# A change to a kernel

A Trainium2 kernel in raw Bass. Each change is traced through the code before it is run; then its result is given, and at the end why.

## The inputs

The reference program's inputs, by name, type and shape:

~~~text
x: float32 [1, 128, 256]
ctx_768: float32 [1, 12544, 192]
L0_xattn_Wq: float32 [256, 256]
L0_xattn_bq: float32 [256]
L0_xattn_Wk: float32 [192, 256]
L0_xattn_bk: float32 [256]
L0_xattn_Wv: float32 [192, 256]
L0_xattn_bv: float32 [256]
L0_xattn_W1: float32 [256, 512]
L0_xattn_b1: float32 [512]
L0_xattn_W2: float32 [512, 256]
L0_xattn_b2: float32 [256]
L0_attn_c_attn_w: float32 [256, 768]
L0_attn_c_attn_b: float32 [768]
L0_attn_c_proj_w: float32 [256, 256]
L0_attn_c_proj_b: float32 [256]
L0_ffn_Wg: float32 [256, 8]
L0_ffn_bg: float32 [8]
L0_ffn_W1: float32 [8, 256, 1024]
L0_ffn_b1: float32 [8, 1024]
L0_ffn_W2: float32 [8, 1024, 256]
L0_ffn_b2: float32 [8, 256]
L1_xattn_Wq: float32 [256, 1024]
L1_xattn_Wk: float32 [192, 1024]
L1_xattn_Wv: float32 [192, 1024]
L1_xattn_Wo: float32 [1024, 256]
L1_xattn_bo: float32 [256]
L1_attn_W: float32 [256, 256]
L1_ffn_router_kernel_DE: float32 [256, 8]
L1_ffn_kernel_gating_EDF: float32 [8, 256, 512]
L1_ffn_kernel_up_EDF: float32 [8, 256, 512]
L1_ffn_kernel_down_EFD: float32 [8, 512, 256]
~~~

## The kernel

This version passes the check below. Parts that the changes do not touch are left out, as marked.

~~~python
from contextlib import ExitStack
import numpy as np
import concourse.bass as bass
from concourse import mybir
F32 = mybir.dt.float32
F16 = mybir.dt.float16
ALU = mybir.AluOpType
ACT = mybir.ActivationFunctionType
AX = mybir.AxisListType
P = 128
EPS = 1e-5
H = 16
VS = 32.0
EXP_SHIFT = 8 * 0.6931471805599453
ONES16 = float(np.array([0x3C003C00], np.uint32).view(np.float32)[0])
class Settle:
    def __init__(self, engine, sem):
        self.engine, self.sem, self.n = engine, sem, 0
    def __call__(self, ins):
        self.n += 1
        ins.then_inc(self.sem, 1)
        self.engine.wait_ge(self.sem, self.n)
def bc(ap, axis, shape):
    return ap.unsqueeze(axis).to_broadcast(shape)
def by_rows(region, a, n):
    return region[:, 0:a * n].rearrange("p (a n) -> p a n", a=a)
def perceiver_kernel(nc, d, out):
    _, N_TOK, D = d["x"].shape
    _, M, C = d["ctx_768"].shape
    NE = d["L0_ffn_Wg"].shape[1]
    F0 = d["L0_ffn_W1"].shape[2]
    F1 = d["L1_ffn_kernel_gating_EDF"].shape[2]
    assert N_TOK == P and D == 2 * P and C == 192 and M % P == 0
    NT = M // P
    CH = 7
    NCH = NT // CH
    assert NT % CH == 0
    CW = CH * C
    MAXC = 448
    MAXB = 2
    BLK = MAXC * MAXB
    NMAX = M // BLK
    assert NMAX * BLK == M
    DIRECT = (2, 5, 8, 11)
    COPIED = tuple(s for s in range(NMAX) if s not in DIRECT)
    CB = C - P
    HI_ROW, LO_ROW, K_C = 64, 96, 97
    NF, NF1 = F0 // P, F1 // P
    CLEN = CH * P
    with ExitStack() as ctx:
        def sb(name, shape, dt):
            return ctx.enter_context(nc.sbuf_tensor(name, shape, dt))
        def sem(name):
            return ctx.enter_context(nc.semaphore(name))
        ctxT_a_hi = sb("ctxT_a_hi", [P, M], F16)
        ctxT_a_lo = sb("ctxT_a_lo", [P, M], F16)
        ctxT_b = sb("ctxT_b", [P, M], F16)
        ctxT_c = sb("ctxT_c", [P, M], F16)
        q_all = sb("q_all", [P, 5, H * P], F16)
        q_a_hi, q_a_lo, q_b, q_c, q_m = (q_all[:, n, :] for n in range(5))
        q_s = q_a_lo
        keys = q_b.rearrange("p (n b j k) -> p n b j k", n=2, b=2, j=2)
        k_both, k_hi = keys[:, 0], keys[:, 1]
        scratch = q_all[:, :, :].rearrange("p a b -> p (a b)").bitcast(F32)
        p16 = sb("p16", [P, 4, 8 * P], F16)
# ... lines 66 to 73 left out
        bias_rows = tail[0:8, 784:784 + D]
        wv16 = sb("wv16", [P, 4, 1024], F16)
        v16 = sb("v16", [P, 2 * 8 * 130], F16)
        W = sb("W", [P, 9744], F32)
# ... lines 78 to 91 left out
        ps = ctx.enter_context(nc.psum_tensor("ps", [P, 8, 512], F32))
# ... lines 93 to 97 left out
        COLS_IN, TAIL_IN, GATE_IN = 6 * 16, 14 * 16, 16 * 16
        PROJ_IN = (3 * 16, 6 * 16)
        REST_IN = (5 * 16, 8 * 16)
        def exp0_in(e):
            return 32 * (e // 3 + 1)
        def exp1_in(e):
            return (96, 96, 64)[e % 3] + 48 * (e // 3 + 1)
# ... lines 105 to 111 left out
        ln_var, ln_rstd, ln_xn, ln_turned, ln_made = (
            sem(n) for n in ("ln_var", "ln_rstd", "ln_xn", "ln_turned", "ln_made"))
# ... lines 114 to 117 left out
        max_scored, max_reduced, max_copied, max_merged, shift_made, shift_turned, rows_made = (
            sem(n) for n in ("max_scored", "max_reduced", "max_copied", "max_merged", "shift_made",
                             "shift_turned", "rows_made"))
        keys_summed, keys_hi0, keys_hi1, keys_low, keys_beside = (
            sem(n) for n in ("keys_summed", "keys_hi0", "keys_hi1", "keys_low", "keys_beside"))
        values_summed, values_hi, values_made = (sem(n) for n in ("values_summed", "values_hi", "values_made"))
        scored, exped, low_made, weighed, att_made = (
# ... lines 125 to 127 left out
        step_pe, step_act, step_dve = sem("step_pe"), sem("step_act"), sem("step_dve")
        gate_in, gate_exped, gate_made, gate_pr = (sem(n) for n in ("gate_in", "gate_exped", "gate_made", "gate_pr"))
        x_made = sem("x_made")
        hid_summed, hid_made, hid_act, exp_summed, exp_added = (
            sem(n) for n in ("hid_summed", "hid_made", "hid_act", "exp_summed", "exp_added"))
        q_rows_blank = sem("q_rows_blank")
        CL, row = {}, 0
        for name, n in (("L0_xattn_bq", 2), ("L0_xattn_bk", 2), ("L0_xattn_bv", 2), ("L0_xattn_b1", 4),
# ... lines 136 to 138 left out
        BR = {name: n for n, name in enumerate(("L0_xattn_b2", "L0_attn_c_attn_b", "L0_attn_c_proj_b",
                                                "L1_xattn_bo", "L0_ffn_bg"))}
        def col(name, i):
            return cols[:, CL[name] + i:CL[name] + i + 1]
        def row_select(name):
            return ident[0:8, BR[name]:BR[name] + 1].to_broadcast([8, P])
# ... lines 145 to 148 left out
        L0.wq, L0.wk, L0.wkT, L0.wv = W[:, 0:512], W[:, 512:1024], W[:, 1024:1536], W[:, 1536:2048]
        L0.project, L0.v_tiles, L0.split, L0.inner = True, 4, 4, 256
        L0.rows = W[0:1, 0:1024]
        L0.banks, L0.wk_banks = ((5, 6, 7),), (5,)
        L0.s_banks = (0, 1, 2, 3, 6)
        L1.n, L1.dh, L1.hp, L1.mask, L1.scale = 1, 64, 2, head64, 0.125
        L1.wq, L1.wk, L1.wkT = W[:, 0:2048], W[:, 2048:4096], W[:, 4096:6144]
        L1.wv, L1.wo = stage[:, 0:2048], stage[:, 2048:4096]
        L1.project, L1.v_tiles, L1.split, L1.inner = False, 2, 8, 1024
        L1.rows = stage[0:1, 0:1024]
        L1.banks, L1.wk_banks = ((2, 3, 4), (5, 6, 7)), (0, 1)
        L1.s_banks = (0, 1, 2, 3)
        for L in (L0, L1):
            L.vw = 2 * L.dh + 2
            L.per_bank = 512 // L.vw if L.dh == 64 else 8
            L.gw = 8 * L.dh
            L.nI = L.inner // P
            L.nf = L.nI * (L.hp // 4 if L.hp > 4 else 1)
            L.kmax = K_C if L.project else CB
        L0.wkT0, L1.wkT0 = 0, 1
        L0.q0, L1.q0 = 0, L0.nI
        L0.f0, L1.f0 = 0, L0.nf
        FOLDED = (L0.nf, L0.nf + L1.nf)
        v_whole = v16[:, 544:544 + 1024].bitcast(F32).rearrange("p (t h c) -> p t h c", t=4, h=4)
        W1_OFF, W2_OFF, CA_OFF = 2048, 3072, 4096
        def wview(off, a, b):
            return W[:, off:off + a * b].rearrange("p (a b) -> p a b", a=a)
        def v_tile(L, n):
            w = L.split * L.vw
            b = n % L.v_tiles
            return v16[:, b * w:(b + 1) * w].rearrange("p (h c) -> p h c", h=L.split)
        qT = p16[:, 0, 0:2 * P].bitcast(F32)
        def spread_of(L):
            return p16[:, 1:3, :].rearrange("p a b -> p (a b)").bitcast(F32)[:, 0:L.hp * P].rearrange(
                "p (h q) -> p h q", h=L.hp)
# ... lines 184 to 187 left out
        N_DIRECT, N_COPIED = len(DIRECT), len(COPIED)
# ... lines 189 to 193 left out
        def max_left(L, turn):
            if turn < 0:
                return None
            kind, h, s = max_turns[turn]
            if kind == "rows":
                return rows_made, 4 * L.n + h + 1
            if s in DIRECT:
                return max_reduced, L.n * H * N_DIRECT + h * N_DIRECT + DIRECT.index(s) + 1
            return max_copied, L.n * H * N_COPIED + h * N_COPIED + COPIED.index(s) + 1
        def last_max_turn(half):
            return max(i for i in range(len(max_turns)) if i % 4 == half)
        def units_of(L):
            units = []
            for g in range(2):
                for t in range(NT):
                    units += [(g, t, 0), (g, t, 1)]
                    if g == 0 and t == 3:
                        units += [("rows", 0, 0), ("rows", 1, 0)]
            return units
        UNITS = units_of(L0)
        PLACE = {u: i for i, u in enumerate(UNITS)}
        def n_scored(L, g, t, j):
            return L.n * 4 * NT + (g * NT + t) * 2 + j + 1
        def n_exped(L, g, t, j):
            return n_scored(L, g, t, j)
        def n_low(L, g, t, j):
            i = g * NT + t
            return i + 1 if L.project else 2 * NT + 2 * i + j + 1
        def n_weighed(L, g, t):
            return L.n * 2 * NT + g * NT + t + 1
        def unit_left(L, i):
            nb = len(L.s_banks)
            if i < nb:
                return max_left(L, last_max_turn(L.s_banks[i] // MAXB))
            u = UNITS[i - nb]
            if u[0] == "rows":
                return rows_made, 4 * L.n + 2 + u[1] + 1
            if L.project and u[2] == 1:
                return exped, n_exped(L, *u)
            return low_made, n_low(L, *u)
        def s_bank(L, i):
            return L.s_banks[i % len(L.s_banks)]
        V_BANK, O_BANK, K_BANK = 4, 5, 7
        KW = 2 * P
        def out_cols(L, h):
            o = (h % L.per_bank) * L.vw
            return ps[:, O_BANK + h // L.per_bank, o:o + L.vw]
        def p_split(L, part, b, j):
            o = (2 * part + b) * L.split * P + j * 512
            return p16_flat[:, o:o + 512]
# ... lines 244 to 261 left out
        HI_BANK, B_BANK, LO_BANK = (0, 1), (2, 3), 4
        g_pr, g_w = small[:, 240:248], small[:, 248:256]
        PE_AT, PE_HID, PE_FFN, PE_QK, PE_V, PE_SC, PE_PT, PE_AV, PE_AT2, PE_PR = range(1, 11)
        PE_WT, PE_B2, PE_AT3, PE_WO, PE_VS, PE_VT, PE_VY = range(11, 18)
        A_VTOK, A_EXP, A_PT, A_AT2, A_WT, A_AT3, A_VEXP, A_VT = range(1, 9)
        D_AT, D_HID, D_SPREAD, D_CENTRED, D_PT, D_ATT, D_VCEN, D_VROWS = range(1, 9)
        def sync(sp):
            def load_blocks(s, region, src):
                a, n = src.shape[0] // P, src.shape[1]
                sp.dma_start(by_rows(region, a, n), src.rearrange("(a p) n -> p a n", p=P)).then_inc(s, 16)
            def load_split(s, region, src):
                n = src.shape[1]
                sp.dma_start(region[:, 0:n], src[0:P, :]).then_inc(s, 16)
                sp.dma_start(region[0:CB, n:2 * n], src[P:C, :]).then_inc(s, 16)
            ctx_dram = d["ctx_768"][0].rearrange("(p t) c -> p (t c)", p=P)
            def load_chunk(c):
                if c >= 3:
                    sp.wait_ge(ctx_split, c - 2)
                sp.dma_start(ctx32[c % 3], ctx_dram[:, c * CW:(c + 1) * CW]).then_inc(ld_ctx[c % 3], 16)
# ... lines 281 to 312 left out
            def load_expert0(e):
                region = EXPERT0[e % 3]
                load_blocks(ld_exp[e % 3], region[:, 0:2048], d["L0_ffn_W1"][e])
                load_blocks(ld_exp[e % 3], region[:, 2048:4096], d["L0_ffn_W2"][e])
# ... lines 317 to 320 left out
            for e in range(1, NE + 1):
                if e + 2 < NE:
                    sp.wait_ge(exp_summed, e)
                    load_expert0(e + 2)
                elif e + 2 == NE:
                    sp.wait_ge(exp_summed, e)
                    load_blocks(ld_w, L1.wq, d["L1_xattn_Wq"])
                    load_split(ld_w, L1.wk, d["L1_xattn_Wk"])
                elif e + 1 == NE:
                    sp.wait_ge(exp_summed, e)
                    load_split(ld_w2, L1.wv, d["L1_xattn_Wv"])
                    load_blocks(ld_w2, L1.wo, d["L1_xattn_Wo"])
            def load_expert1(e):
                region = EXPERT1[e % 3]
                load_blocks(ld_exp[e % 3], region[:, 0:1024], d["L1_ffn_kernel_gating_EDF"][e])
                load_blocks(ld_exp[e % 3], region[:, 1024:2048], d["L1_ffn_kernel_up_EDF"][e])
                load_blocks(ld_exp[e % 3], region[:, 2048:3072], d["L1_ffn_kernel_down_EFD"][e])
# ... lines 338 to 342 left out
            for e in range(1, NE + 1):
                if e + 2 < NE:
                    sp.wait_ge(exp_summed, NE + e)
                    load_expert1(e + 2)
            sp.wait_ge(exp_added, 2 * NE)
            sp.dma_start(out[0], x[:, :]).then_inc(st_out, 16)
            sp.wait_ge(st_out, 16)
        def gpsimd(pool):
            settle = Settle(pool, pool_own)
            def rsqrt_var(k):
                rstd = small[:, 8:9]
                pool.wait_ge(ln_var, k + 1)
                pool.tensor_tensor(rstd, rstd, minus_half[:, :], ALU.pow).then_inc(ln_rstd, 1)
            def split_weights(w, n, off):
                top, rest = w[:, 0:n], w[0:CB, n:2 * n]
                cs = slice(off, off + n)
                settle(pool.tensor_scalar(top, top, VS, None, ALU.mult))
                settle(pool.tensor_copy(wv16[:, 0, cs], top))
                settle(pool.tensor_tensor(wv16[:, 1, cs], top, wv16[:, 0, cs], ALU.subtract))
                settle(pool.tensor_scalar(rest, rest, VS, None, ALU.mult))
                settle(pool.tensor_copy(wv16[0:CB, 2, cs], rest))
                settle(pool.tensor_tensor(wv16[0:CB, 3, cs], rest, wv16[0:CB, 2, cs], ALU.subtract))
                settle(pool.tensor_copy(wv16[CB:P, 2, cs], rest))
            def split_wv(L):
                pool.wait_ge(ld_w2, REST_IN[L.n])
                split_weights(L.wv, L.inner, 0)
                if L.project:
                    pool.wait_ge(fold_done, FOLDED[0])
                    split_weights(L.wk, L.inner, L.inner)
                    pool.wait_ge(cols_made, 1)
                    bk = CL["L0_xattn_bk"]
                    settle(pool.tensor_scalar(bk_scaled, cols[:, bk:bk + 2], VS, None, ALU.mult))
                for b in range(L.v_tiles):
                    v4 = v_tile(L, b)
                    pool.memset(v4[:, :, L.dh:L.dh + 1], 1.0)
                    last = pool.memset(v4[:, :, L.dh + 1:L.dh + 2], 0.0)
                if L.project:
                    settle(pool.memset(v_whole, 0.0))
                    last = pool.memset(v_whole[:, :, :, L.dh:L.dh + 1], 1.0)
                last.then_inc(wv_made, 1)
            pool.memset(ident[:, :], 0.0)
            pool.memset(causal[:, :], 0.0)
# ... lines 385 to 391 left out
                               pattern=[[-1, P]], channel_multiplier=1)
            pool.affine_select(out=head16[:, :], in_=head16[:, :], compare_op=ALU.is_ge, fill=0.0, base=0,
                               pattern=[[-16, 8]], channel_multiplier=1)
            settle(pool.affine_select(out=head64[:, :], in_=head64[:, :], compare_op=ALU.is_ge, fill=0.0, base=0,
                                      pattern=[[-64, 2]], channel_multiplier=1))
            pool.affine_select(out=head16[:, :], in_=head16[:, :], compare_op=ALU.is_ge, fill=0.0, base=15,
                               pattern=[[16, 8]], channel_multiplier=-1)
            pool.affine_select(out=head64[:, :], in_=head64[:, :], compare_op=ALU.is_ge, fill=0.0, base=63,
                               pattern=[[64, 2]], channel_multiplier=-1)
            pool.affine_select(out=lower[:, :, :], in_=lower[:, :, :], compare_op=ALU.is_ge, fill=0.0, base=-1,
                               pattern=[[1, NE], [-1, NE]], channel_multiplier=0).then_inc(constants, 1)
            pool.wait_ge(constants, 1)
            for t in (q_c, q_m):
                pool.memset(t[CB:P, :].bitcast(F32), 0.0)
            pool.memset(ctxT_c[CB:P, :].bitcast(F32), ONES16)
            pool.memset(k_hi[CB:P], VS).then_inc(rows_blank, 1)
            pool.wait_ge(rows_blank, 1)
            rsqrt_var(0)
            split_wv(L0)
            for m in range(NT):
                pool.wait_ge(keys_summed, m + 1)
                if m >= 2:
                    g, t = (m - 2) // (NT // 2), (m - 2) % (NT // 2) * 2 + 1
                    pool.wait_ge(scored, n_scored(L0, g, t, 1))
                pool.wait_ge(keys_hi0, m + 1)
                settle(pool.tensor_copy(k_hi[0:CB, m % 2, 0, :], k_both[0:CB, m % 2, 0, :]))
                pool.wait_ge(keys_hi1, m + 1)
                pool.tensor_copy(k_hi[0:CB, m % 2, 1, :], k_both[CB:P, m % 2, 1, :]).then_inc(keys_beside, 1)
                pool.wait_ge(keys_beside, m + 1)
            rsqrt_var(1)
            rsqrt_var(2)
            rsqrt_var(3)
            split_wv(L1)
            rsqrt_var(4)
            rsqrt_var(5)
        def tensor(pe):
            def mm(out_, lhsT, rhs, start, stop, **kw):
                return pe.matmul(out_, lhsT, rhs, start=start, stop=stop, **kw)
            def turn_xn(k, bank):
                pe.wait_ge(ln_xn, k + 1)
                pe.transpose(ps[:, bank, 0:P], xn[:, 0:P], ident[:, :])
                pe.transpose(ps[:, bank, P:2 * P], xn[:, P:2 * P], ident[:, :]).then_inc(ln_turned, 1)
            def turn_chunk(c):
                c16 = ctx16[c % 4]
                hi, b, lo = (ps[:, n, :].bitcast(F16) for n in (HI_BANK[c % 2], B_BANK[c % 2], LO_BANK))
                pe.wait_ge(ctx_split, c + 1)
                if c >= 2:
# ... lines 439 to 443 left out
                for t in range(CH):
                    s = slice(t * P, (t + 1) * P)
                    pe.transpose(b[0:CB, s], c16[:, t, P:C], ident16[:, :])
                    ins = pe.transpose(b[CB:P, s], c16[:, t, C + P:2 * C], ident16[:, :])
                ins.then_inc(b_turned, 1)
                if c >= 1:
# ... lines 450 to 453 left out
            def turn_wk(L, n):
                wkA, wkB = L.wk[:, 0:L.inner], L.wk[0:CB, L.inner:2 * L.inner]
                bank = L.wk_banks[n % len(L.wk_banks)]
                if n >= len(L.wk_banks):
                    pe.wait_ge(wkT_made, L.wkT0 + n - len(L.wk_banks) + 1)
                for j in range(2):
                    i = 2 * n + j
                    pe.transpose(ps[:, bank, j * C:j * C + P], wkA[:, i * P:(i + 1) * P], ident[:, :])
                    ins = pe.transpose(ps[:, bank, j * C + P:(j + 1) * C], wkB[:, i * P:(i + 1) * P],
                                       ident[0:CB, 0:CB])
                ins.then_inc(wk_turned, 1)
            def project_q(L, i):
                wq = by_rows(L.wq, 2, L.inner)
                bank = L.banks[0][2]
                if i:
                    pe.wait_ge(q_scaled, L.q0 + i)
                if L is L0 and i:
                    pe.wait_ge(fold_done, L.f0 + i * L.nf // L.nI)
                mm(ps[:, bank, 0:P], wq[:, 0, i * P:(i + 1) * P], xnT[:, 0, :], True, False)
                mm(ps[:, bank, 0:P], wq[:, 1, i * P:(i + 1) * P], xnT[:, 1, :], False, True).then_inc(q_projected, 1)
            def fold(L, n):
                per = L.nf // L.nI
                i, j = n // per, n % per * 4
                nh = min(4, L.hp)
                w = nh * P
                wkT = by_rows(L.wkT, L.nI, 256)
                bank_a, bank_b, bank_c = L.banks[n % len(L.banks)]
                pe.wait_ge(spread_made, L.q0 + i + 1)
                if n >= len(L.banks):
                    pe.wait_ge(fold_done, L.f0 + n - len(L.banks) + 1)
                rhs = spread_of(L)[:, j:j + nh, :]
                mm(ps[:, bank_a, 0:w], wkT[:, i, 0:P], rhs, True, True)
                ins = mm(ps[:, bank_b, 0:w], wkT[:, i, P:256], rhs, True, True)
                if L is L0:
                    ins = mm(ps[0:1, bank_c, 0:w], col("L0_xattn_bk", i), rhs, True, True)
                ins.then_inc(fold_summed, 1)
            def turn_shift(L, g, k, bank):
                pe.wait_ge(shift_made, 2 * L.n + g + 1)
                for j in range(4):
                    n = 8 * g + 4 * k + j
                    ins = pe.transpose(ps[0:1, bank, j * P:(j + 1) * P], mx_all[:, n:n + 1], ident[:, :])
                ins.then_inc(shift_turned, 1)
            def score_maxima(L):
                for turn, (kind, h, s) in enumerate(max_turns):
                    half = turn % 4
                    if left := max_left(L, turn - 4):
                        pe.wait_ge(*left)
                    if kind == "rows":
                        turn_shift(L, 0, h, MAXB * half)
                        continue
                    hs = slice(h * P, (h + 1) * P)
                    for b in range(MAXB):
                        ks = slice((s * MAXB + b) * MAXC, (s * MAXB + b + 1) * MAXC)
                        o = ps[:, half * MAXB + b, 0:MAXC]
                        mm(o, q_a_hi[:, hs], ctxT_a_hi[:, ks], True, False)
                        ins = mm(o, q_m[0:L.kmax, hs], ctxT_c[0:L.kmax, ks], False, True)
                    ins.then_inc(max_scored, 1)
            def project_keys(m):
                g, first = m // (NT // 2), m % (NT // 2) * KW
                ks = slice(first, first + KW)
                ws = slice(L0.inner + g * P, L0.inner + (g + 1) * P)
                if m:
                    pe.wait_ge(keys_low, m)
                o = ps[:, K_BANK, 0:KW]
                mm(o, wv16[:, 0, ws], ctxT_a_hi[:, ks], True, False)
                mm(o, wv16[:, 1, ws], ctxT_a_hi[:, ks], False, False)
                mm(o, wv16[:, 0, ws], ctxT_a_lo[:, ks], False, False)
                mm(o, wv16[:, 2, ws], ctxT_b[:, ks], False, False)
                mm(o, wv16[0:CB, 3, ws], ctxT_c[0:CB, ks], False, True).then_inc(keys_summed, 1)
            def value_products(o, ks, vs):
                mm(o, ctxT_a_hi[:, ks], wv16[:, 0, vs], True, False)
                mm(o, ctxT_a_hi[:, ks], wv16[:, 1, vs], False, False)
                mm(o, ctxT_a_lo[:, ks], wv16[:, 0, vs], False, False)
                mm(o, ctxT_b[:, ks], wv16[:, 2, vs], False, False)
                return mm(o, ctxT_c[0:CB, ks], wv16[0:CB, 3, vs], False, True)
            def project_values(m):
                g = m // (NT // 2)
                vs = slice(g * L0.gw, (g + 1) * L0.gw)
                if m:
                    pe.wait_ge(values_made, m)
                for u in range(2):
                    t = m % (NT // 2) * 2 + u
                    ins = value_products(ps[:, V_BANK, u * L0.gw:(u + 1) * L0.gw], slice(t * P, (t + 1) * P), vs)
                ins.then_inc(values_summed, 1)
            def score(L, g, t, j):
                i = PLACE[g, t, j]
                bank = s_bank(L, i)
                pe.wait_ge(*unit_left(L, i))
                qs = slice(g * 1024 + j * 512, g * 1024 + (j + 1) * 512)
                ks = slice(t * P, (t + 1) * P)
                if L.project:
                    m = (g * NT + t) // 2
                    own = slice(t % 2 * P, (t % 2 + 1) * P)
                    pe.wait_ge(keys_low, m + 1)
                    pe.wait_ge(keys_beside, m + 1)
                    mm(ps[:, bank, :], k_both[:, m % 2, j, own], q_s[:, qs], True, False)
                    ins = mm(ps[:, bank, :], k_hi[0:K_C, m % 2, j, own], q_c[0:K_C, qs], False, True)
                else:
                    mm(ps[:, bank, :], ctxT_a_hi[:, ks], q_a_hi[:, qs], True, False)
                    mm(ps[:, bank, :], ctxT_a_hi[:, ks], q_a_lo[:, qs], False, False)
                    mm(ps[:, bank, :], ctxT_a_lo[:, ks], q_a_hi[:, qs], False, False)
                    mm(ps[:, bank, :], ctxT_b[:, ks], q_b[:, qs], False, False)
                    ins = mm(ps[:, bank, :], ctxT_c[0:K_C, ks], q_c[0:K_C, qs], False, True)
                ins.then_inc(scored, 1)
            def weigh_values(L, g, t):
                last, b = t == NT - 1, t % 2
                if L.project:
                    pe.wait_ge(exped, n_exped(L, g, t, 1))
                    pe.wait_ge(values_made, (g * NT + t) // 2 + 1)
                    pe.wait_ge(low_made, n_low(L, g, t, 0))
                else:
                    pe.wait_ge(exped, n_exped(L, g, t, 1))
                    pe.wait_ge(values_made, NT + g * NT + t + 1)
                    pe.wait_ge(low_made, n_low(L, g, t, 1))
                if t == 0 and g:
                    pe.wait_ge(att_made, 2 * L.n + g)
                v4 = v_tile(L, g * NT + t)
                kw = dict(skip_group_check=True)
                for h in range(L.split):
                    o = out_cols(L, h)
                    first = t == 0 and h % L.per_bank == 0
                    hh = slice(h % 4 * P, (h % 4 + 1) * P)
                    mm(o, p_split(L, 0, b, h // 4)[:, hh], v4[:, h, :], first, False, **kw)
                    ins = mm(o[:, 0:L.dh + 2], p_split(L, 1, b, h // 4)[:, hh], v4[:, h, 0:L.dh + 2], False, last, **kw)
                for i in range(8 - L.split):
                    ins = mm(ps[32 * i:32 * (i + 1), O_BANK, 256:256 + P], v_whole[:, (g * NT + t) % 4, i, :],
                             p_whole[b][:, i * P:(i + 1) * P], False, last, **kw)
                ins.then_inc(weighed, 1)
            def attend(L):
                score_maxima(L)
                pe.wait_ge(wv_made, L.n + 1)
                for half in (V_BANK // MAXB, 3):
                    pe.wait_ge(*max_left(L, last_max_turn(half)))
                if L.project:
                    project_keys(0)
                    project_values(0)
                for g in range(2):
                    pe.wait_ge(rows_made, 4 * L.n + 2 * g + 2)
                    for t in range(NT + 1):
                        m = (g * NT + t) // 2
                        if t < NT:
                            if L.project:
                                if t % 2 == 0 and m + 1 < NT:
                                    project_keys(m + 1)
                            else:
                                if g or t:
                                    pe.wait_ge(values_made, NT + g * NT + t)
                                value_products(ps[:, V_BANK, 0:L.gw], slice(t * P, (t + 1) * P),
                                               slice(g * L.gw, (g + 1) * L.gw)).then_inc(values_summed, 1)
                            for j in range(2):
                                score(L, g, t, j)
                        if g == 0 and t == 3:
                            for k in range(2):
                                i = PLACE["rows", k, 0]
                                pe.wait_ge(*unit_left(L, i))
                                turn_shift(L, 1, k, s_bank(L, i))
                        if t:
                            weigh_values(L, g, t - 1)
                        if L.project and t % 2 == 0 and t < NT and m + 1 < NT:
                            project_values(m + 1)
                    if L.project:
                        pe.wait_ge(outT_made, g + 1)
                        pe.transpose(ps[:, O_BANK, 384:384 + P], att[:, 512:512 + P], ident[:, :]).then_inc(outT_turned, 1)
# ... lines 617 to 711 left out
            def down0(e):
                b = e % 2
                w2 = by_rows(EXPERT0[e % 3][:, 2048:4096], NF, D)
                pe.wait_ge(hid_made, 2 * (e + 1))
                if e >= 2:
                    pe.wait_ge(exp_added, e - 1)
                for f in range(NF):
                    ins = mm(ps[:, 6 + b, 0:D], hT2[b][:, f, :], w2[:, f, :], f == 0, f == NF - 1)
                ins.then_inc(exp_summed, 1)
            for e in range(NE + 1):
                if e < NE:
                    hidden0(e)
                else:
                    pe.wait_ge(ld_w, PROJ_IN[1])
                    for n in range(L1.nI // 2):
                        turn_wk(L1, n)
                if e:
                    down0(e - 1)
            turn_xn(3, 2)
            pe.wait_ge(wkT_made, 5)
            pe.wait_ge(ln_made, 4)
            for i in range(L1.nI):
                project_q(L1, i)
                fold(L1, i)
            pe.wait_ge(fold_done, FOLDED[1])
            attend(L1)
            wo = by_rows(L1.wo, 8, D)
            pe.wait_ge(att_made, 4)
            for i in range(8):
                ins = pe.transpose(ps[:, 1 + i // 4, (i % 4) * P:(i % 4 + 1) * P], att[:, i * P:(i + 1) * P], ident[:, :])
            ins.then_inc(step_pe, 1)
            pe.wait_ge(step_act, A_AT3)
            for a in range(8):
                mm(ps[:, 3, 0:D], attT1[:, a, :], wo[:, a, :], a == 0, False)
            mm(ps[:, 3, 0:D], row_select("L1_xattn_bo"), bias_rows, False, True).then_inc(step_pe, 1)
            turn_xn(4, 0)
            pe.wait_ge(ln_made, 5)
            for a in range(2):
                ins = mm(ps[:, 1, 0:P], xnT[:, a, :], xnT[:, a, :], a == 0, a == 1)
            ins.then_inc(step_pe, 1)
            wsum, vac = small[:, 20:22], small[:, 18:19]
# ... lines 753 to 766 left out
            def hidden1(e):
                b = e % 2
                region = EXPERT1[e % 3]
                pe.wait_ge(ld_exp[e % 3], exp1_in(e))
                if e >= 2:
                    pe.wait_ge(hid_made, 2 * NE + e - 1)
                for o, w in ((ps[:, 2 + 2 * b, :], by_rows(region[:, 0:1024], 2, F1)),
                             (ps[:, 3 + 2 * b, :], by_rows(region[:, 1024:2048], 2, F1))):
                    for f in range(NF1):
                        for a in range(2):
                            ins = mm(o[:, f * P:(f + 1) * P], w[:, a, f * P:(f + 1) * P], xnT[:, a, :], a == 0, a == 1)
                    ins.then_inc(hid_summed, 1)
            def down1(e):
                b = e % 2
                wdn = by_rows(EXPERT1[e % 3][:, 2048:3072], NF1, D)
                pe.wait_ge(hid_made, 2 * NE + e + 1)
                if e >= 2:
                    pe.wait_ge(exp_added, NE + e - 1)
                for f in range(NF1):
                    ins = mm(ps[:, 6 + b, 0:D], fuse[b][:, f, :], wdn[:, f, :], f == 0, f == NF1 - 1)
                ins.then_inc(exp_summed, 1)
            for e in range(NE + 1):
                if e < NE:
# ... lines 790 to 792 left out
        def scalar(act):
            def exp(out_, in_, scale=1.0):
                return act.activation(out_, in_, ACT.Exp, scale=scale)
            def copy_xnT(k, bank):
                act.wait_ge(ln_turned, k + 1)
                act.copy(xnT[:, :, :], ps[:, bank, 0:2 * P].rearrange("p (a b) -> p a b", a=2)).then_inc(ln_made, 1)
            def cast_chunk(c):
                act.wait_ge(ld_ctx[c % 3], 16 * (c // 3 + 1))
                if c >= 4:
                    act.wait_ge(lo_turned, c - 3)
                act.copy(ctx16[c % 4][:, :, 0:C],
                         ctx32[c % 3].rearrange("p (t c) -> p t c", t=CH)).then_inc(ctx_hi_cast, 1)
            def copy_wkT(L, n):
                wkT = by_rows(L.wkT, L.nI, 256)
                bank = L.wk_banks[n % len(L.wk_banks)]
                act.wait_ge(wk_turned, L.wkT0 + n + 1)
                src = ps[:, bank, 0:2 * C].rearrange("p (j c) -> p j c", j=2)
                act.copy(wkT[:, 2 * n:2 * n + 2, 0:C], src)
                act.copy(wkT[:, 2 * n:2 * n + 2, C:256], src[:, :, P:C]).then_inc(wkT_made, 1)
            def fold_out(L, n):
                w = min(4, L.hp) * P
                s = slice(n * w, (n + 1) * w)
                bank_a, bank_b, _ = L.banks[n % len(L.banks)]
                act.wait_ge(fold_summed, L.f0 + n + 1)
                act.copy(q_a_hi[:, s], ps[:, bank_a, 0:w])
                if L.project:
                    act.copy(q_m[0:CB, s], ps[0:CB, bank_b, 0:w]).then_inc(fold_hi, 1)
                else:
                    act.copy(q_b[:, s], ps[:, bank_b, 0:w]).then_inc(fold_hi, 1)
# ... lines 822 to 834 left out
            def bias_keys(m):
                g = m // (NT // 2)
                act.wait_ge(keys_summed, m + 1)
                if m >= 2:
                    gr, t = (m - 2) // (NT // 2), (m - 2) % (NT // 2) * 2 + 1
                    act.wait_ge(scored, n_scored(L0, gr, t, 1))
                act.activation(k_both[0:CB, m % 2, 0, :], ps[0:CB, K_BANK, 0:KW], ACT.Identity,
                               bias=bk_scaled[0:CB, g:g + 1]).then_inc(keys_hi0, 1)
            def attend(L):
                act.wait_ge(fold_done, FOLDED[L.n])
                copy_maxima(L)
                act.wait_ge(max_merged, (L.n + 1) * H * (N_COPIED - 1))
                scale = 1.0 / VS if L.project else 1.0
                if L.project:
                    bias_keys(0)
                for g in range(2):
                    for t in range(NT):
                        b, m = t % 2, (g * NT + t) // 2
                        if L.project and t % 2 == 0 and m + 1 < NT:
                            bias_keys(m + 1)
                        for j in range(2):
                            bank = s_bank(L, PLACE[g, t, j])
                            act.wait_ge(scored, n_scored(L, g, t, j))
                            if g or t >= 2:
                                gp, tp = (g, t - 2) if t >= 2 else (g - 1, NT - 2 + t)
                                act.wait_ge(weighed, n_weighed(L, gp, tp))
                            if L.project and j == 1:
                                exp(p_whole[b], ps[:, bank, :], scale).then_inc(exped, 1)
                            else:
                                exp(p_split(L, 0, b, j), ps[:, bank, :], scale)
                                exp(ps[:, bank, :], ps[:, bank, :], scale).then_inc(exped, 1)
            def copy_attT(n, dst, bank, value):
                nb = -(-n // 4)
                w = min(n, 4) * P
                act.wait_ge(step_pe, value)
                return act.copy(dst.rearrange("p (b i) q -> p b (i q)", b=nb), ps[:, bank:bank + nb, 0:w])
            def gate(k, second):
                act.wait_ge(gate_pr, 1 if k == 0 else 2)
                exp(g_pr, g_pr).then_inc(gate_exped, 1)
                if second:
                    act.wait_ge(gate_pr, 3)
                    exp(g_pr, g_pr).then_inc(gate_exped, 1)
# ... lines 877 to 904 left out
            def gelu0(e):
                b = e % 2
                for k in range(NF // 4):
                    act.wait_ge(hid_summed, 2 * e + k + 1)
                    if e >= 2:
                        act.wait_ge(exp_summed, e - 1)
                    for j in range(4):
                        f = 4 * k + j
                        ins = act.activation(hT2[b][:, f, :], ps[:, 2 + 2 * b + k, j * P:(j + 1) * P],
                                             ACT.Gelu_apprx_tanh, bias=col("L0_ffn_b1", e * NF + f))
                    ins.then_inc(hid_made, 1)
            for e in range(NE):
                gelu0(e)
            for n in range(L1.nI // 2):
                copy_wkT(L1, n)
            copy_xnT(3, 2)
            act.wait_ge(q_rows_blank, 1)
            for n in range(L1.nf):
                fold_out(L1, n)
            attend(L1)
            copy_attT(8, attT1, 1, PE_AT3).then_inc(step_act, 1)
            copy_xnT(4, 0)
            act.wait_ge(step_dve, D_VCEN)
            exp(prob, prob).then_inc(step_act, 1)
            act.wait_ge(step_pe, PE_VT)
            act.copy(probT, ps[:, 2, 0:P])
            act.copy(va_rows, ps[0:1, 2, P:4 * P]).then_inc(step_act, 1)
            copy_xnT(5, 0)
            gate(1, True)
            for e in range(NE):
                b = e % 2
                act.wait_ge(hid_summed, 2 * NE + 2 * e + 1)
# ... lines 937 to 939 left out
        def vector(dve):
            settle = Settle(dve, dve_own)
            def ts(out_, a, s1, s2, op0, op1=None):
                if op1 is None:
                    return dve.tensor_scalar(out_, a, s1, None, op0)
                return dve.tensor_scalar(out_, a, s1, s2, op0, op1)
            def tt(out_, a, b, op):
                return dve.tensor_tensor(out_, a, b, op)
            def layernorm(k):
                stats, mv, rstd = small[:, 0:6], small[:, 6:8], small[:, 8:9]
                settle(dve.bn_stats(stats, x[:, :]))
                settle(dve.bn_aggr(mv, stats))
                ts(rstd, mv[:, 1:2], EPS, None, ALU.add).then_inc(ln_var, 1)
                dve.wait_ge(ln_rstd, k + 1)
                ts(xn[:, :], x[:, :], mv[:, 0:1], rstd, ALU.subtract, ALU.mult).then_inc(ln_xn, 1)
            def residual(bank, value, n):
                dve.wait_ge(step_pe, value)
                tt(x[:, :], ps[:, bank, 0:D], x[:, :], ALU.add).then_inc(x_made, 1)
                dve.wait_ge(x_made, n)
            def split_chunk(c):
                whole = ctx32[c % 3].rearrange("p (t c) -> p t c", t=CH)
                dve.wait_ge(ld_ctx[c % 3], 16 * (c // 3 + 1))
                dve.wait_ge(ctx_hi_cast, c + 1)
                tt(ctx16[c % 4][:, :, C:2 * C], whole, ctx16[c % 4][:, :, 0:C], ALU.subtract).then_inc(ctx_split, 1)
            def chunk_out(c):
                s, w = slice(c * CLEN, (c + 1) * CLEN), CLEN
                b, lo = (ps[:, n, :].bitcast(F16) for n in (B_BANK[c % 2], LO_BANK))
                dve.wait_ge(b_turned, c + 1)
                dve.tensor_copy(ctxT_b[:, s], b[:, 0:w]).then_inc(b_out, 1)
                dve.wait_ge(lo_turned, c + 1)
                dve.tensor_copy(ctxT_a_lo[:, s], lo[:, 0:w]).then_inc(lo_out, 1)
                dve.wait_ge(b_out, c + 1)
                dve.tensor_copy(ctxT_c[0:CB, s], ctxT_b[0:CB, s]).then_inc(c_out, 1)
            def spread_q(L, i):
                src = ps[:, L.banks[0][2], 0:P]
                dve.wait_ge(q_projected, L.q0 + i + 1)
                if L is L0:
                    ts(qT, src, col("L0_xattn_bq", i), L.scale, ALU.add, ALU.mult).then_inc(q_scaled, 1)
                else:
                    ts(qT, src, L.scale, None, ALU.mult).then_inc(q_scaled, 1)
                dve.wait_ge(q_scaled, L.q0 + i + 1)
                if i:
                    dve.wait_ge(fold_summed, L.f0 + i * L.nf // L.nI)
                tt(spread_of(L), bc(qT, 1, [P, L.hp, P]), bc(L.mask[:, :], 2, [P, L.hp, P]),
                   ALU.mult).then_inc(spread_made, 1)
            def fold_out(L, n):
                per = L.nf // L.nI
                j, nh = n % per * 4, min(4, L.hp)
                w = nh * P
                s = slice(n * w, (n + 1) * w)
                bank_a, bank_b, bank_c = L.banks[n % len(L.banks)]
                if L.project:
                    def by_head(ap):
                        return ap.rearrange("p (h q) -> p h q", h=4)
                    rows = slice(16 * j, 16 * j + CB)
                    own = spread_of(L)[rows, j:j + nh, :]
                    dve.wait_ge(spread_made, L.q0 + n // per + 1)
                    dve.wait_ge(fold_summed, L.f0 + n + 1)
                    dve.tensor_copy(by_head(q_s[0:CB, s]), own)
                    settle(dve.tensor_copy(by_head(q_s[CB:P, s]), own))
                    tt(by_head(q_c[0:CB, s]), own, by_head(q_s[rows, s]), ALU.subtract)
                    dve.wait_ge(fold_hi, L.f0 + n + 1)
                    chi = att[0:1, 512 + n % 2 * 256:512 + (n % 2 + 1) * 256].bitcast(F16)
                    settle(dve.tensor_copy(chi, ps[0:1, bank_c, 0:w]))
                    dve.wait_ge(rows_blank, 1)
                    dve.tensor_copy(q_m[HI_ROW:HI_ROW + 1, s], chi)
                    tt(q_m[LO_ROW:LO_ROW + 1, s], ps[0:1, bank_c, 0:w], chi, ALU.subtract).then_inc(fold_done, 1)
                else:
                    dve.wait_ge(fold_hi, L.f0 + n + 1)
                    tt(q_a_lo[:, s], ps[:, bank_a, 0:w], q_a_hi[:, s], ALU.subtract)
                    tt(q_c[0:CB, s], ps[0:CB, bank_b, 0:w], q_b[0:CB, s], ALU.subtract)
                    dve.tensor_copy(q_m[0:CB, s], q_b[0:CB, s]).then_inc(fold_done, 1)
            def shift_columns(g):
                m = mx_all[:, 8 * g:8 * g + 8]
                settle(dve.tensor_reduce(m, mpart[:, 8 * g:8 * g + 8, :], AX.X, ALU.max))
                ts(m, m, -1.0, EXP_SHIFT, ALU.mult, ALU.add).then_inc(shift_made, 1)
            def shift_rows(L, g, k, bank):
                hi = L.rows[:, k * 256:(k + 1) * 256].bitcast(F16)
                s = slice(1024 * g + 512 * k, 1024 * g + 512 * (k + 1))
                dve.wait_ge(shift_turned, 4 * L.n + 2 * g + k + 1)
                dve.wait_ge(wv_made, L.n + 1)
                settle(dve.tensor_copy(hi, ps[0:1, bank, :]))
                tt(q_c[LO_ROW:LO_ROW + 1, s], ps[0:1, bank, :], hi, ALU.subtract)
                dve.tensor_copy(q_c[HI_ROW:HI_ROW + 1, s], hi).then_inc(rows_made, 1)
            def maxima(L):
                n = 0
                for turn, (kind, h, s) in enumerate(max_turns):
# ... lines 1027 to 1035 left out
                    else:
# ... lines 1037 to 1039 left out
                        if i:
                            dve.wait_ge(max_copied, (L.n * H + h) * N_COPIED + i + 1)
                            tt(running, copied[before] if i == 1 else running, copied[c], ALU.max).then_inc(max_merged, 1)
                            dve.wait_ge(max_merged, (L.n * H + h) * (N_COPIED - 1) + i)
                    if s == NMAX - 1:
# ... lines 1045 to 1051 left out
            def split_keys(m):
                g, b = m // (NT // 2), m % 2
                top, low = slice(0, CB), slice(CB, P)
                kp, bk = ps[:, K_BANK, 0:KW], bk_scaled[:, g:g + 1]
                dve.wait_ge(keys_summed, m + 1)
                if m >= 2:
                    gr, t = (m - 2) // (NT // 2), (m - 2) % (NT // 2) * 2 + 1
# ... lines 1059 to 1066 left out
            def split_values(m, free):
                dh, vw = L0.dh, L0.vw
                w = 2 * 4 * vw
                v = v16[:, m % 2 * w:(m % 2 + 1) * w].rearrange("p (t h c) -> p t h c", t=2, h=4)
                vp = ps[:, V_BANK, 0:2 * L0.gw].rearrange("p (t h c) -> p t h c", t=2, h=8)
                dve.wait_ge(values_summed, m + 1)
                if free:
                    dve.wait_ge(weighed, free)
                dve.tensor_copy(v[:, :, :, 0:dh], vp[:, :, 0:4, :]).then_inc(values_hi, 1)
                dve.tensor_copy(v_whole[:, m % 2 * 2:m % 2 * 2 + 2, :, 0:dh], vp[:, :, 4:8, :])
                dve.wait_ge(values_hi, m + 1)
                tt(v[:, :, :, dh + 2:vw], vp[:, :, 0:4, :], v[:, :, :, 0:dh], ALU.subtract).then_inc(values_made, 1)
            def split_values1(g, t):
                L, i = L1, g * NT + t
                v4 = v_tile(L, i)
                vp = ps[:, V_BANK, 0:L.gw].rearrange("p (h c) -> p h c", h=8)
                dve.wait_ge(values_summed, NT + i + 1)
                if i >= 2:
                    dve.wait_ge(weighed, 2 * NT + i - 1)
                dve.tensor_copy(v4[:, :, 0:L.dh], vp).then_inc(values_hi, 1)
                dve.wait_ge(values_hi, NT + i + 1)
                tt(v4[:, :, L.dh + 2:L.vw], vp, v4[:, :, 0:L.dh], ALU.subtract).then_inc(values_made, 1)
# ... lines 1089 to 1113 left out
            def attend(L):
                maxima(L)
                if L.project:
                    split_keys(0)
                    split_values(0, 0)
                for g in range(2):
                    for t in range(NT + 1):
                        m = (g * NT + t) // 2
                        if t < NT:
                            if L.project and t % 2 == 0 and m + 1 < NT:
                                split_keys(m + 1)
                            for j in range(2):
                                if L.project and j == 1:
                                    continue
                                b, bank = t % 2, s_bank(L, PLACE[g, t, j])
                                if j == 0 and not L.project:
                                    split_values1(g, t)
                                dve.wait_ge(exped, n_exped(L, g, t, j))
                                tt(p_split(L, 1, b, j), ps[:, bank, :], p_split(L, 0, b, j),
                                   ALU.subtract).then_inc(low_made, 1)
                        if g == 0 and t == 1:
                            shift_columns(1)
                        if g == 0 and t == 3:
                            for k in range(2):
                                shift_rows(L, 1, k, s_bank(L, PLACE["rows", k, 0]))
                        if L.project and t % 2 == 0 and t < NT and m + 1 < NT:
                            split_values(m + 1, n_weighed(L, g, t - 1) if g or t else 0)
                    normalise(L, g)
# ... lines 1142 to 1173 left out
            def add_expert(e, first):
                b = e % 2
                dve.wait_ge(exp_summed, first + e + 1)
                dve.scalar_tensor_tensor(out=x[:, :], in0=ps[:, 6 + b, 0:D], scalar=g_w[:, e:e + 1], in1=x[:, :],
                                         op0=ALU.mult, op1=ALU.add).then_inc(exp_added, 1)
                dve.wait_ge(exp_added, first + e + 1)
# ... lines 1180 to 1209 left out
            for n in range(4):
                ins = ts(qkT[:, n, :], ps[:, 1, n * P:(n + 1) * P], col("L0_attn_c_attn_b", n),
                         0.25 if n < 2 else 1.0, ALU.add, ALU.mult)
            settle(ins)
            for i in range(2):
# ... lines 1215 to 1225 left out
            settle(dve.tensor_reduce(tot, sa_prob, AX.X, ALU.add))
            settle(dve.reciprocal(tot, tot))
            dve.wait_ge(step_pe, PE_PT)
            dve.tensor_copy(sa_probT[:, 8:16, :].rearrange("p (b j) q -> p b (j q)", b=2),
                            ps[:, 2:4, :]).then_inc(step_dve, 1)
            dve.wait_ge(step_pe, PE_AV)
            tt(att[:, 0:D].rearrange("p (h d) -> p h d", h=H), ps[:, 4, 0:D].rearrange("p (h d) -> p h d", h=H),
               bc(tot, 2, [P, H, 16]), ALU.mult).then_inc(step_dve, 1)
            residual(6, PE_PR, 2)
            layernorm(2)
            gate(0, 1, False)
            residual(1, PE_B2, 3)
            for e in range(NE):
                add_expert(e, 0)
            layernorm(3)
            dve.memset(q_c[CB:P, :].bitcast(F32), 0.0).then_inc(q_rows_blank, 1)
            dve.wait_ge(q_rows_blank, 1)
            for i in range(L1.nI):
                spread_q(L1, i)
                fold_out(L1, i)
            attend(L1)
            residual(3, PE_WO, 4)
            layernorm(4)
            tmx, ttot, vac, spr = small[:, 16:17], small[:, 17:18], small[:, 18:19], small[:, 19:20]
            wsum = small[:, 20:22]
            dve.wait_ge(step_pe, PE_VS)
            settle(dve.tensor_reduce(tmx, ps[:, 1, 0:P], AX.X, ALU.max))
            ts(prob, ps[:, 1, 0:P], tmx, 1.0 / 16, ALU.subtract, ALU.mult).then_inc(step_dve, 1)
            dve.wait_ge(step_act, A_VEXP)
            settle(dve.tensor_reduce(ttot, prob, AX.X, ALU.add))
            settle(dve.reciprocal(ttot, ttot))
            settle(ts(prob, prob, ttot, None, ALU.mult))
            settle(ts(mask, prob, 0.01, None, ALU.is_lt))
            settle(tt(mask, mask, prob, ALU.mult))
            dve.tensor_reduce(vac, mask, AX.X, ALU.add)
            settle(tt(prob, prob, mask, ALU.subtract))
# ... lines 1262 to 1271 left out
            for e in range(NE):
# ... lines 1273 to 1275 left out
                if e >= 2:
                    dve.wait_ge(exp_summed, NE + e - 1)
                tt(fuse[b].rearrange("p f q -> p (f q)"), ps[:, 3 + 2 * b, :], sig[b], ALU.mult).then_inc(hid_made, 1)
                if e:
# ... lines 1280 to 1287 left out
_OUTS = [((1, 128, 256), "float32")]
def kernel(**inputs):
# ... lines 1290 to 1295 left out
    for name in inputs:
        a = _np.ascontiguousarray(inputs[name])
        arrays[f"in_{name}_dram"] = a
        args[name] = nc.dram_tensor(f"in_{name}_dram", a.shape, _mybir.dt.from_np(a.dtype), kind="ExternalInput").ap()
    shape, dtype = _OUTS[0]
    out = nc.dram_tensor("out_0_dram", shape, _mybir.dt.from_np(_np.dtype(dtype)), kind="ExternalOutput").ap()
# ... lines 1302 to 1305 left out
~~~

## The check

Each version is built for the chip and then run in the instruction-level simulator with its race detector on. The run must end, and the outputs must be finite and agree with the reference within bounds. A version can fail by a data race, a semaphore race, a deadlock, NaN or inf, wrong values, a read of memory that it has not written, or a refusal by the build. The simulator fills memory that was never written with NaN and refuses most reads of bytes that still belong to an earlier tile. The race detector takes semaphore waits and drains, with what follows from them, as order. Queue order serves between TensorE's matmuls and transposes, except in the row-tile case below; on another engine it does not order a compute instruction's write after an earlier compute instruction's read, whatever the distance. It also counts as data races, when nothing orders them, two engines on one PSUM bank and 32-partition quadrant, reads included; two matmuls from different row tiles of one tiling mode into one bank and quadrant; and two Pool instructions in which different Q7 cores both read or both write the same 16 partitions, the cores being counted from each operand's start partition. A wait on an engine's compute instruction covers its earlier compute instructions. Most reads of SBUF or PSUM bytes last written under another tensor's name are refused, padding included.

## Change 1, to the kernel above

~~~diff
--- before.py
+++ after.py
@@ -44,7 +44,7 @@
     DIRECT = (2, 5, 8, 11)
     COPIED = tuple(s for s in range(NMAX) if s not in DIRECT)
     CB = C - P
-    HI_ROW, LO_ROW, K_C = 64, 96, 97
+    HI_ROW, LO_ROW = 64, 96
     NF, NF1 = F0 // P, F1 // P
     CLEN = CH * P
     with ExitStack() as ctx:
@@ -164,7 +164,6 @@
             L.gw = 8 * L.dh
             L.nI = L.inner // P
             L.nf = L.nI * (L.hp // 4 if L.hp > 4 else 1)
-            L.kmax = K_C if L.project else CB
         L0.wkT0, L1.wkT0 = 0, 1
         L0.q0, L1.q0 = 0, L0.nI
         L0.f0, L1.f0 = 0, L0.nf
@@ -404,6 +403,7 @@
             for t in (q_c, q_m):
                 pool.memset(t[CB:P, :].bitcast(F32), 0.0)
             pool.memset(ctxT_c[CB:P, :].bitcast(F32), ONES16)
+            pool.memset(wv16[CB:P, 3, :].bitcast(F32), 0.0)
             pool.memset(k_hi[CB:P], VS).then_inc(rows_blank, 1)
             pool.wait_ge(rows_blank, 1)
             rsqrt_var(0)
@@ -420,6 +420,11 @@
                 pool.wait_ge(keys_beside, m + 1)
             rsqrt_var(1)
             rsqrt_var(2)
+            pool.wait_ge(step_pe, PE_B2)
+            for t in (q_c, q_m):
+                last = pool.memset(t[CB:P, :].bitcast(F32), 0.0)
+            last.then_inc(q_rows_blank, 1)
+            pool.wait_ge(q_rows_blank, 1)
             rsqrt_var(3)
             split_wv(L1)
             rsqrt_var(4)
@@ -506,7 +511,7 @@
                         ks = slice((s * MAXB + b) * MAXC, (s * MAXB + b + 1) * MAXC)
                         o = ps[:, half * MAXB + b, 0:MAXC]
                         mm(o, q_a_hi[:, hs], ctxT_a_hi[:, ks], True, False)
-                        ins = mm(o, q_m[0:L.kmax, hs], ctxT_c[0:L.kmax, ks], False, True)
+                        ins = mm(o, q_m[:, hs], ctxT_c[:, ks], False, True)
                     ins.then_inc(max_scored, 1)
             def project_keys(m):
                 g, first = m // (NT // 2), m % (NT // 2) * KW
@@ -519,13 +524,13 @@
                 mm(o, wv16[:, 1, ws], ctxT_a_hi[:, ks], False, False)
                 mm(o, wv16[:, 0, ws], ctxT_a_lo[:, ks], False, False)
                 mm(o, wv16[:, 2, ws], ctxT_b[:, ks], False, False)
-                mm(o, wv16[0:CB, 3, ws], ctxT_c[0:CB, ks], False, True).then_inc(keys_summed, 1)
+                mm(o, wv16[:, 3, ws], ctxT_c[:, ks], False, True).then_inc(keys_summed, 1)
             def value_products(o, ks, vs):
                 mm(o, ctxT_a_hi[:, ks], wv16[:, 0, vs], True, False)
                 mm(o, ctxT_a_hi[:, ks], wv16[:, 1, vs], False, False)
                 mm(o, ctxT_a_lo[:, ks], wv16[:, 0, vs], False, False)
                 mm(o, ctxT_b[:, ks], wv16[:, 2, vs], False, False)
-                return mm(o, ctxT_c[0:CB, ks], wv16[0:CB, 3, vs], False, True)
+                return mm(o, ctxT_c[:, ks], wv16[:, 3, vs], False, True)
             def project_values(m):
                 g = m // (NT // 2)
                 vs = slice(g * L0.gw, (g + 1) * L0.gw)
@@ -547,13 +552,13 @@
                     pe.wait_ge(keys_low, m + 1)
                     pe.wait_ge(keys_beside, m + 1)
                     mm(ps[:, bank, :], k_both[:, m % 2, j, own], q_s[:, qs], True, False)
-                    ins = mm(ps[:, bank, :], k_hi[0:K_C, m % 2, j, own], q_c[0:K_C, qs], False, True)
+                    ins = mm(ps[:, bank, :], k_hi[:, m % 2, j, own], q_c[:, qs], False, True)
                 else:
                     mm(ps[:, bank, :], ctxT_a_hi[:, ks], q_a_hi[:, qs], True, False)
                     mm(ps[:, bank, :], ctxT_a_hi[:, ks], q_a_lo[:, qs], False, False)
                     mm(ps[:, bank, :], ctxT_a_lo[:, ks], q_a_hi[:, qs], False, False)
                     mm(ps[:, bank, :], ctxT_b[:, ks], q_b[:, qs], False, False)
-                    ins = mm(ps[:, bank, :], ctxT_c[0:K_C, ks], q_c[0:K_C, qs], False, True)
+                    ins = mm(ps[:, bank, :], ctxT_c[:, ks], q_c[:, qs], False, True)
                 ins.then_inc(scored, 1)
             def weigh_values(L, g, t):
                 last, b = t == NT - 1, t % 2
@@ -734,6 +739,7 @@
                 project_q(L1, i)
                 fold(L1, i)
             pe.wait_ge(fold_done, FOLDED[1])
+            pe.wait_ge(q_rows_blank, 1)
             attend(L1)
             wo = by_rows(L1.wo, 8, D)
             pe.wait_ge(att_made, 4)
@@ -918,7 +924,7 @@
             for n in range(L1.nI // 2):
                 copy_wkT(L1, n)
             copy_xnT(3, 2)
-            act.wait_ge(q_rows_blank, 1)
+            act.wait_ge(exp_summed, NE)
             for n in range(L1.nf):
                 fold_out(L1, n)
             attend(L1)
@@ -1238,11 +1244,10 @@
             for e in range(NE):
                 add_expert(e, 0)
             layernorm(3)
-            dve.memset(q_c[CB:P, :].bitcast(F32), 0.0).then_inc(q_rows_blank, 1)
-            dve.wait_ge(q_rows_blank, 1)
             for i in range(L1.nI):
                 spread_q(L1, i)
                 fold_out(L1, i)
+            dve.wait_ge(q_rows_blank, 1)
             attend(L1)
             residual(3, PE_WO, 4)
             layernorm(4)
~~~

### Trace

1. Hunks in order.
   - `K_C` and `L.kmax` are removed.
   - Pool start: `pool.memset(wv16[CB:P, 3, :].bitcast(F32), 0.0)` is added before the `rows_blank` increment.
   - Pool, after `rsqrt_var(2)`: a wait on `step_pe >= PE_B2`, zeroing of rows 64..127 of `q_c` and `q_m`, one increment of `q_rows_blank`, a wait on it.
   - Tensor: the matmuls in `score_maxima`, `project_keys`, `value_products` and `score` widen to 128 contraction rows.
   - Tensor: a wait on `q_rows_blank` before `attend(L1)`.
   - Scalar: `act.wait_ge(q_rows_blank, 1)` becomes `act.wait_ge(exp_summed, NE)`.
   - Vector: the memset of `q_c` and its wait go; a wait on `q_rows_blank` is added after the L1 folds, before `attend(L1)`.

2. Removed names. `K_C` was used in `L.kmax` and in both branches of `score`; `kmax` was used in `score_maxima`. All printed uses are replaced. Left-out line ranges could hold another, but the diff gives no sign of one. A leftover `K_C` would be a NameError, and the printed lines show no leftover.

3. The new wv16 memset. `wv16` is [128, 4, 1024] F16, so `[64:128, 3, :]` is 1024 halves, bitcast to 512 floats, with aligned start. Pool writes SBUF, which is legal. Who else writes those bytes? `split_weights` writes `wv16[0:CB, 3, cs]`, `wv16[CB:P, 2, cs]`, and planes 0 and 1 on all rows. Plane 3 rows 64..127 have no other printed writer. Do PE readers come after it? `project_keys` and `project_values` follow `pe.wait_ge(wv_made, L.n + 1)`, whose increment by Pool follows `pool.wait_ge(rows_blank, 1)`. The memset precedes the `rows_blank` instruction, and a wait on an engine's compute instruction covers its earlier compute instructions. Ordered. For L1, plane 3 rows 64..127 stay zero.

4. Values of the widened value and key products. `ctxT_c[64:128]` is filled with `ONES16` (0x3C00, fp16 1.0) over M columns, and `chunk_out` writes only `ctxT_c[0:CB]`. 1.0 × 0 = 0 for every added row. M columns bitcast to F32 cover all M. No NaN and no change.

5. `score_maxima` for L0. Rows 97..127 of `q_m` are added. Pool's first memset zeroes `q_m[64:128]`; `fold_out` L0 writes row 64 (`HI_ROW`) and row 96 (`LO_ROW`). The rest are zero and ctxT_c is 1.0. Rows 65..95 were already read by 0:97. Values stand. Does PE see the memset before reading? The vector engine waits `rows_blank` before writing `q_m[HI_ROW]`, then increments `fold_done`; Scalar waits `fold_done`. PE reads maxima after folds as before: in the passing code rows 65..95 came from that same memset. PE's path includes `wait_ge(fold_done, ...)` before the L0 attend in a left-out range, and at L1 in print. Same ordering covers rows 97..127.

6. `score` for L0. `k_hi[64:128]` is memset to VS = 32.0 in F16 for every (b, j, k): `k_hi[CB:P]` covers all. `q_c` rows: memset zero, then row 64 and row 96 from `shift_rows`. Rows 97..127 contribute 32 × 0. But `keys` live in `q_b`, and `k_hi` is `keys[:,1]`; who else writes `q_b[64:128]` in L0? `fold_out` for L0 writes `q_m[0:CB]`, `q_a_hi`, `q_s`, `q_c` and not `q_b`. Copies write `k_hi[0:CB]`. `k_both` is `keys[:,0]`, a different half. Is `scratch`, an F32 view of `q_all`, used while these rows matter? Its use is left out; rows 64..96 of the same buffers were already in use before the change, and those views span all partitions.

7. L1 `q_m`. Here the old `kmax` was CB, so rows 64..127 were not read. Now all 128 rows are read against ctxT_c rows of 1.0. Rows 64 and 96 of `q_m` were written with L0 chi/clo, and rows 64..127 must be zeroed: the new Pool loop does `q_c` and `q_m`. L1 `fold_out` writes `q_m[0:CB, s]` only. So the maximum gets nothing extra. Good in value.

8. L1 `q_c`. Pool zeroes rows 64..127, later `shift_rows(L1)` writes rows 64 and 96. Rows 97..127 zero. `shift_rows` runs from Vector's `attend(L1)`, which is after `dve.wait_ge(q_rows_blank, 1)`. Ordered after the Pool memset.

9. Is Pool's new memset after earlier accesses of those bytes? PE readers: L0 `score` and maxima precede in PE order the step numbered PE_B2 = 12 on `step_pe`, so the wait covers all PE reads. Vector writes of `q_c`/`q_m` in L0 (`fold_out`, `shift_rows`) are followed by PE reads through `fold_done` and `rows_made`, so PE_B2 covers those transitively. What about `scratch` (an F32 view of `q_all`), used between L0 attention and L1? The printed lines do not show its users. Self-attention or the gates or FFN could put tiles such as `sa_prob`, `hT2` or `sig` there. With `scratch` over all of `q_all`, planes 3 and 4 (`q_c`, `q_m`) are columns 3·1024..5·1024 of F32. The original zeroed `q_c` at Vector only after `layernorm(3)`, after all L0 experts were added, and Scalar waited on that before writing `q_a_hi` and `q_b`. That placement suggests that something in `q_all` lives through the experts; expert hidden tiles `hT2` or a weight region (`EXPERT0`) may be there.

10. Test that. Scalar's replacement wait `exp_summed >= NE` puts its writes of `q_a_hi`/`q_b` after PE's `down0` steps, which suggests that `hT2` or similar lies in `q_all`. hT2: NF blocks × 128, two buffers, written by Scalar in `gelu0`, read by `down0`. F0: `2048 = NF*...`: `L0_ffn_W1` [256, F0] occupies 2048 F32 columns, so F0 = 1024 and NF = 8. Each hT2 buffer is then 8 × 128 = 1024 F32 columns, two = 2048 columns, and `q_all` has 5·2048/2 = 5120 F32 columns. Two buffers starting at column 0 would fill `q_a_hi` and `q_a_lo`, clear of `q_c`/`q_m` at 3072..5119. The definition is left out, so placement at 3072 or above cannot be excluded.

11. Does anything else in `scratch` survive past PE_B2? The `sa_` tiles end before PE_PR = 10; `sa_probT` has 16 × 128 = 2048 columns or more. PE reads of these precede PE_B2. Vector's `att`/`sa_prob` uses are consumed by PE_PT and PE_AT2 steps, hence covered. Vector's `reciprocal(tot)` and reduce of `sa_prob` precede a Vector `step_dve` increment that PE waits for before projecting. The chosen PE_B2 matches an end of self-attention and gate steps. If `hT2` sits in lower columns, this is clean.

12. Semaphore counts. PE_B2 is step 12 on `step_pe`; `step_pe` is incremented only by PE. Pool waits `>= 12` after `rsqrt_var(2)`. Vector reaches `residual(1, PE_B2, 3)` without needing Pool beyond `rsqrt_var(2)`, and `gate(0, ...)` precedes it. Does PE_B2 need Pool? The printed Pool code has nothing between. `rsqrt_var(3)` waits `ln_var >= 4`, after Vector's experts. No cycle. `q_rows_blank` gets one increment, from Pool; three waits for 1: Pool, PE, Vector. Pool's wait also covers both memsets. No second incrementer remains.

13. Two Pool memsets in a row: different tensors `q_c` and `q_m`, both at start partition 64, same core mapping, no shared bytes. The preceding Pool user of rows 64..127 is the old memset, followed by waits.

14. Scalar `fold_out(L1)` now waits `exp_summed >= NE`. It writes `q_a_hi` and `q_b` on all partitions. Earlier it was ordered after Vector's `layernorm(3)`. It also waits `fold_summed`, which needs `spread_made` by Vector after `layernorm(3)`, so Vector's earlier accesses are still covered. Pool's L0 accesses to `k_hi` in `q_b` (`tensor_copy`) were read by PE after `keys_beside`; covered by the PE chain. Fine.

15. L1 `fold_out` on Vector writes `q_c[0:64]` and `q_m[0:64]`; Pool's memset is rows 64..127. Disjoint. Vector writes to `q_a_lo` follow `fold_hi`. PE waits `q_rows_blank` before `attend(L1)`.

16. Row-tile question: K = 97 versus 64 versus 128. Widening from 0:64 to 0:128 makes accumulating matmuls share one full row tile, which removes the mix of tilings rather than adding one.

17. Weighing. Every widened read finds zeros against finite partners, and each is ordered. The riskiest new access is the early zeroing of `q_c`/`q_m` rows 64..127 while the experts run; `pool.wait_ge(step_pe, PE_B2)` closes it for all PE users up to then, with `scratch` tenants of the expert phase unseen. The forecast is a pass.

Verdict before the run: it passes the check (chance of passing: 77 in 100).

### Result

The version passed the check. It also gave the right result on a Trainium2 chip.

## Why change 1 passed

A near version failed with a data race:

~~~text
RaceCondition: Serialization hazard (Pool instruction with Q7 core 0 writing SBUF partitions 64-79 then Pool instruction with Q7 core 4 writing SBUF partitions 64-79): the earlier instruction is Pool instruction #249 and engine Pool is only synchronized with Pool instructions through #247 when the current instruction issues; two Q7 cores both reading, or both writing, the same 16 SBUF partitions at the same time can corrupt data and hang the Pool engine (seen on trn2 hardware). Make the Pool engine wait for the earlier instruction's completion before it issues the current one.
Earlier instruction:
[cut]
~~~

From that version to this one:

~~~diff
--- before.py
+++ after.py
@@ -425,4 +425,5 @@
                 last = pool.memset(t[CB:P, :].bitcast(F32), 0.0)
             last.then_inc(q_rows_blank, 1)
+            pool.wait_ge(q_rows_blank, 1)
             rsqrt_var(3)
             split_wv(L1)
~~~

The version holds because Pool waits for its late memsets to complete before the next full-height Pool write. `pool.memset(t[CB:P, :].bitcast(F32), 0.0)` starts at partition 64, so core 0 writes partitions 64-79. The next Pool compute is `rsqrt_var(3)`, whose `rstd = small[:, 8:9]` starts at partition 0; there core 4 writes 64-79. The bytes differ, yet the check counts two cores writing the same 16 partitions.

In the passing version `pool.wait_ge(q_rows_blank, 1)` stands between them. The near version differs only by lacking it, and its message describes this: core 0, then core 4, both writing 64-79, with Pool only synchronized through #247, which leaves out instruction #249. The operands are cut; likely #249 is the `q_m` memset and the later one the `rstd` power.

The wait inside `rsqrt_var`, `pool.wait_ge(ln_var, k + 1)`, does not help. Vector's `layernorm(3)` increments `ln_var` without waiting for Pool's memsets; `dve.wait_ge(q_rows_blank, 1)` comes only after the L1 folds.

The deciding rule comes from the message. The Trainium skill's GPSIMD page agrees that consecutive Pool instructions are no barrier between cores.

The memset added at the start, `wv16[CB:P, 3, :]`, also starts at 64, and `pool.wait_ge(rows_blank, 1)` covers it.

The trace in hindsight. The forecast was right, but the deciding risk was missed. Step 13 looked at Q7 cores yet compared only the two memsets with each other. Its "The preceding Pool user of rows 64..127 is the old memset" holds for the bytes of `q_c` and `q_m` but is false for partitions 64..127, which are what the core rule counts: `rsqrt_var(2)` writes `small[:, 8:9]` on all 128 partitions just before, and `rsqrt_var(3)` does so just after. It also calls `q_c` and `q_m` different tensors, though they are two planes of `q_all`. Step 12 noted that Pool's wait covers both memsets, without saying what it keeps apart. Step 17 therefore picked the right access, the early zeroing, but named only the wait before it and not the one after it.

Steps 9 to 11 rested on guesses about left-out `scratch` and `hT2` placement; step 2 rested on left-out lines. The pass settles those doubts for the simulator run. The trace's numbers, such as PE_B2 = 12 and 5120 columns, recount correctly.

To carry over. When a Pool instruction starting at partition 64 is added beside Pool instructions starting at 0, check that a wait for its completion or an explicit drain stands on Pool before the next one in which different Q7 cores both read or both write the same partitions, even when the bytes differ.
